# A change to a kernel

A Trainium2 kernel in raw Bass. Each change is traced through the code before it is run; then its result is given, and at the end why.

## The inputs

The reference program's inputs, by name, type and shape:

~~~text
x: float32 [128, 128, 128]
adj: float32 [128, 128, 128]
nodemask: float32 [128, 128]
L0_gnn_alpha: float32 [1]
L0_gnn_W: float32 [128, 128]
L0_gnn_b: float32 [128]
L1_gnn_weight: float32 [5, 128, 128]
L1_gnn_w_ih: float32 [384, 128]
L1_gnn_w_hh: float32 [384, 128]
L1_gnn_b_ih: float32 [384]
L1_gnn_b_hh: float32 [384]
~~~

## The kernel

This version passes the check below. Parts that the changes do not touch are left out, as marked.

~~~python
from contextlib import ExitStack
import concourse.bass as bass
from concourse import mybir
P = 128
QUADS = 4
BATCH = 4
COLS = BATCH * P
MESSAGE_SCALE = 1024.0
EPS = 1e-5
F32 = mybir.dt.float32
F32R = mybir.dt.float32r
F16 = mybir.dt.float16
ALU = mybir.AluOpType
ACT = mybir.ActivationFunctionType
AX_X = mybir.AxisListType.X
def resnorm_graph_kernel(nc, x, adj, nodemask, alpha, w0, b0, weight, w_ih, w_hh, b_ih, b_hh, out):
    GRAPHS, NODES, FEATS = x.shape
    LAYERS = weight.shape[0]
    GATES = w_ih.shape[0] // FEATS
    assert NODES == P and FEATS == P and GRAPHS == P and GATES == 3
    NQ = GRAPHS // BATCH
    GROUPS = NQ // QUADS
    STEPS = LAYERS * QUADS
    assert GROUPS * QUADS == NQ and GROUPS % 2 == 0 and LAYERS == 5
    x_v = x.rearrange("(m b) n f -> m n b f", b=BATCH)
    adj_v = adj.rearrange("(m b) i j -> m i b j", b=BATCH)
    out_v = out.rearrange("(m b) n f -> m n b f", b=BATCH)
    with ExitStack() as ctx:
        def sb(name, shape, dt=F32):
            return ctx.enter_context(nc.sbuf_tensor(name, shape, dt))
        def sem(name):
            return ctx.enter_context(nc.semaphore(name))
# ... lines 33 to 39 left out
        alpha_col = sb("alpha_col", [P, 1])
        b0_rows = sb("b0_rows", [P, P])
# ... lines 42 to 49 left out
        bias_rz = sb("bias_rz", [P, 2])
        eps_tile = sb("eps_tile", [P, BATCH])
        minus_half = sb("minus_half", [P, BATCH])
        adj_raw = sb("adj_raw", [P, 2, COLS])
        x_raw = sb("x_raw", [P, 2, COLS])
        deg_sum = sb("deg_sum", [P, BATCH])
        deg = sb("deg", [P, BATCH])
        d_inv = sb("d_inv", [P, 2, BATCH])
        xd = sb("xd", [P, COLS])
        normT = sb("normT", [P, COLS])
        convT = sb("convT", [P, COLS])
        y0 = sb("y0", [P, COLS])
        s0 = sb("s0", [P, 2, COLS])
        adj01 = sb("adj01", [P, 2, QUADS, COLS], F16)
        x1 = sb("x1", [P, 2, QUADS, COLS])
        stats0 = sb("stats0", [P, BATCH, 6])
        mv0 = sb("mv0", [P, 2, BATCH, 2])
        ve0 = sb("ve0", [P, 2, BATCH])
        rstd0 = sb("rstd0", [P, 2, BATCH])
        shift0 = sb("shift0", [P, 2, BATCH])
        h = sb("h", [P, QUADS, COLS])
        h_hi = sb("h_hi", [P, QUADS, COLS], F32R)
        h_lo = sb("h_lo", [P, QUADS, COLS], F32R)
# ... lines 73 to 80 left out
        diff = sb("diff", [P, COLS])
        w = sb("w", [P, QUADS, COLS])
        stats1 = sb("stats1", [P, BATCH, 6])
        mv1 = sb("mv1", [P, 2, BATCH, 2])
        ve1 = sb("ve1", [P, 2, BATCH])
        rstd1 = sb("rstd1", [P, 2, BATCH])
        shift1 = sb("shift1", [P, 2, BATCH])
        names = ("ps_t", "ps_agg", "ps_r", "ps_z", "ps_in", "ps_hn", "ps_a", "ps_b")
        ps_t, ps_agg, ps_r, ps_z, ps_in, ps_hn, ps_a, ps_b = (
            ctx.enter_context(nc.psum_tensor(name, [P, COLS], F32)) for name in names)
# ... lines 91 to 103 left out
        msg_mm = sem("msg_mm")
        msg_hi_set = sem("msg_hi_set")
        msg_lo_set = sem("msg_lo_set")
        adj_in = [sem(f"adj_in{i}") for i in range(2)]
        x_in = [sem(f"x_in{i}") for i in range(2)]
        deg_sum_done = sem("deg_sum_done")
        deg_done = sem("deg_done")
        adj01_done = sem("adj01_done")
        d_inv_done = sem("d_inv_done")
        xd_done = sem("xd_done")
        adjT_mm = sem("adjT_mm")
        normT_done = sem("normT_done")
        conv_mm = sem("conv_mm")
        convT_done = sem("convT_done")
        lin_mm = sem("lin_mm")
        y0_done = sem("y0_done")
        s0_done = sem("s0_done")
        mv0_done = sem("mv0_done")
        ve0_done = sem("ve0_done")
        rstd0_done = sem("rstd0_done")
        shift0_done = sem("shift0_done")
        x1_done = sem("x1_done")
# ... lines 126 to 148 left out
        mv1_done = sem("mv1_done")
        ve1_done = sem("ve1_done")
        rstd1_done = sem("rstd1_done")
        shift1_done = sem("shift1_done")
        out_done = sem("out_done")
        stored = [sem(f"stored{q}") for q in range(QUADS)]
        block = ctx.enter_context(nc.Block())
        def quad_cols(b):
            return slice(b * P, (b + 1) * P)
        def by_graph(ap):
            return ap.rearrange("p (b c) -> p b c", b=BATCH)
        def wait(engine, semaphore, count):
            if not isinstance(count, int) or count > 0:
                engine.wait_ge(semaphore, count)
        def over_groups(engine, group):
            group(-1, 1, False, False, True)
            group(0, 0, False, True, True)
            with engine.Fori(0, (GROUPS - 2) // 2) as i:
                group(2 * i + 1, 1, True, True, True)
                group(2 * i + 2, 0, True, True, True)
            group(GROUPS - 1, 1, True, True, False)
            group(GROUPS, 0, True, False, False)
        def there(s, before, here, after):
            return before if s < 0 else here if s < STEPS else after
        def quad_at(s, phase, pace):
            k, rest = divmod(s - phase, pace)
            return k if rest == 0 and 0 <= k < QUADS else None
        DEGREE, SCALE, SPREAD, LINEAR, RESIDUAL, STATS, RSTD, NORMED = range(8)
        def next_at(s, phase, here):
            return quad_at(s, phase, QUADS if here else 2)
        LAST_STATS, LAST_RSTD, LAST_NORMED = 2, 3, 4
        def last_at(s, phase, here):
            return quad_at(s, phase, QUADS) if here else quad_at(s, phase - LAST_STATS, 1)
        def adjT_bank(here):
            return ps_a if here else ps_in
        MSG_BANKS = (ps_z, ps_t, ps_r, ps_agg, ps_hn)
        def first_group(before, here):
            return not before and here
        def setup_slot(s, before, here):
            return not before and not here and s == 3
        @block.sync
        def _(sp):
            def load(m, even_odd):
                wait(sp, adjT_mm, m - 1)
                wait(sp, adj01_done, m - 1)
                sp.dma_start(by_graph(adj_raw[:, even_odd, :]), adj_v[m]).then_inc(adj_in[even_odd], 16)
                wait(sp, s0_done, m - 1)
                sp.dma_start(by_graph(x_raw[:, even_odd, :]), x_v[m]).then_inc(x_in[even_odd], 16)
            def store(m, q):
                wait(sp, out_done, m + 1)
                sp.dma_start(out_v[m], by_graph(w[:, q, :])).then_inc(stored[q], 16)
            behind = 2 * QUADS + 1
            for m in range(behind):
                load(m, m % 2)
            rounds = (NQ - behind) // QUADS
            with sp.Fori(0, rounds) as i:
                for k in range(QUADS):
                    load(QUADS * i + behind + k, (behind + k) % 2)
                    store(QUADS * i + k, k)
            for m in range(behind + rounds * QUADS, NQ):
                load(m, m % 2)
                store(m - behind, (m - behind) % QUADS)
            for m in range(NQ - behind, NQ):
                store(m, m % QUADS)
            for q in range(QUADS):
                sp.wait_ge(stored[q], 16 * GROUPS)
        @block.tensor
        def _(pe):
            pe.wait_ge(ident_set, 2)
            pe.wait_ge(first_in, 16 * 4)
            for i, a in enumerate((w0_in, mask_in, bias_in)):
                last = nc.tensor.transpose(ps_z[:, quad_cols(i)], a[:], ident[:])
            last.then_inc(misc_turned, 1)
            def message_weights():
                pe.wait_ge(weights_in, 16 * 3)
                turns = [(ps_r, g, w_ih_in[:, g, :]) for g in range(GATES)]
                turns += [(ps_hn, g, w_hh_in[:, g, :]) for g in range(GATES)]
                turns += [(ps_hn, GATES, weight_in[:, LAYERS - 1, :])]
                turns += [(ps_agg, l, weight_in[:, l, :]) for l in range(LAYERS - 1)]
                for bank, i, a in turns:
                    last = nc.tensor.transpose(bank[:, quad_cols(i)], a, ident[:])
                last.then_inc(weights_turned, 1)
                pe.wait_ge(misc_set, 1)
                pe.wait_ge(turned_set, 3)
                pe.wait_ge(w_hh_lo_set, 1)
                for l, bank in enumerate(MSG_BANKS):
                    nc.tensor.matmul(bank[:, 0:GATES * P], weightT[:, l, :], w_ihT[:], start=True, stop=True)\
                        .then_inc(msg_mm, 1)
            def product(bank, weights, moving, start, stop):
                (w_hi, w_lo), (m_hi, m_lo) = weights, moving
                nc.tensor.matmul(bank[:], w_lo, m_hi, start=start, stop=False)
                nc.tensor.matmul(bank[:], w_hi, m_lo, start=False, stop=False)
                return nc.tensor.matmul(bank[:], w_hi, m_hi, start=False, stop=stop)
            def group(g, par, before, here, after):
                for s in range(STEPS):
# ... lines 244 to 248 left out
                    def w_state(gate):
                        return w_hh_hi[:, quad_cols(gate)], w_hh_lo[:, quad_cols(gate)]
                    def w_msgs(gate):
                        return msg_hi[:, l, quad_cols(gate)], msg_lo[:, l, quad_cols(gate)]
                    if setup_slot(s, before, here):
                        message_weights()
                    if here:
                        if first_group(before, here) and s == 0:
# ... lines 257 to 280 left out
                    if after and k is not None:
                        m = QUADS * (g + 1) + k
                        wait(pe, xd_done, m + 1)
                        wait(pe, normT_done, m + 1)
                        wait(pe, convT_done, m)
                        if before:
                            wait(pe, w_done, QUADS * g)
                        for b in range(BATCH):
                            last = nc.tensor.matmul(ps_b[:, quad_cols(b)], xd[:, quad_cols(b)],
                                                    normT[:, quad_cols(b)], start=True, stop=True)
                        last.then_inc(conv_mm, 1)
                    if here:
                        wait(pe, cand_done, n)
                        product(ps_in, w_msgs(2), msgs, True, True).then_inc(in_mm, 1)
                    q2, l2 = s2 % QUADS, s2 % STEPS // QUADS
                    g2 = g + s2 // STEPS
# ... lines 297 to 303 left out
                    if there(s2, before, here, after):
# ... lines 305 to 312 left out
                        for b in range(BATCH):
                            a = x1[:, (par + s2 // STEPS) % 2, q2, quad_cols(b)] if l2 == 0 else h[:, q2, quad_cols(b)]
                            last = nc.tensor.transpose(ps_t[:, quad_cols(b)], a, ident[:])
                        last.then_inc(turn_mm, 1)
                    k = next_at(s, SCALE, here)
                    if after and k is not None:
                        m = QUADS * (g + 1) + k
                        pe.wait_ge(adj_in[k % 2], 16 * (2 * (g + 1) + k // 2 + 1))
                        wait(pe, y0_done if here else normT_done, m)
                        for b in range(BATCH):
                            last = nc.tensor.transpose(adjT_bank(here)[:, quad_cols(b)], adj_raw[:, k % 2, quad_cols(b)],
                                                       ident[:])
                        last.then_inc(adjT_mm, 1)
                    if here:
                        wait(pe, z_done, n)
                        product(ps_z, w_state(1), state, True, False)
                        product(ps_z, w_msgs(1), msgs, False, True).then_inc(z_mm, 1)
                    k = next_at(s, LINEAR, here)
                    if after and k is not None:
# ... lines 332 to 341 left out
        def _(act):
# ... lines 343 to 347 left out
            act.dma_start(w_ih_in[:], w_ih.rearrange("(g c) e -> c g e", g=GATES)).then_inc(weights_in, 16)
            act.dma_start(weight_in[:], weight.rearrange("l d e -> d l e")).then_inc(weights_in, 16)
            act.dma_start(w_hh_in[:], w_hh.rearrange("(g c) e -> c g e", g=GATES)).then_inc(weights_in, 16)
            def message_weights():
                act.wait_ge(weights_turned, 1)
                nc.scalar.activation(w_ihT[:], ps_r[:, 0:GATES * P], ACT.Copy).then_inc(turned_set, 1)
                nc.scalar.activation(w_hh_hi[:], ps_hn[:, 0:GATES * P], ACT.Copy).then_inc(w_hh_hi_set, 1)
                nc.scalar.activation(weightT[:, 0:LAYERS - 1, :].rearrange("p l d -> p (l d)"), ps_agg[:],
                                     ACT.Copy).then_inc(turned_set, 1)
                act.wait_ge(w_hh_lo_set, 1)
                nc.scalar.activation(weightT[:, LAYERS - 1, :], ps_hn[:, GATES * P:], ACT.Copy)\
                    .then_inc(turned_set, 1)
                for l, bank in enumerate(MSG_BANKS):
                    act.wait_ge(msg_mm, l + 1)
                    nc.scalar.activation(msg_hi[:, l, :], bank[:, 0:GATES * P], ACT.Copy,
                                         scale=1.0 / MESSAGE_SCALE).then_inc(msg_hi_set, 1)
            def group(g, par, before, here, after):
                for s in range(STEPS):
# ... lines 366 to 371 left out
                    def normed(graphs):
                        last0 = last1 = None
                        for b in graphs:
                            if k0 is not None:
                                wait(act, shift0_done, QUADS * (g + 1) + k0 + 1)
                                last0 = nc.scalar.activation(
                                    x1[:, 1 - par, k0, quad_cols(b)], s0[:, k0 % 2, quad_cols(b)], ACT.Identity,
                                    bias=shift0[:, k0 % 2, b:b + 1], scale=rstd0[:, k0 % 2, b:b + 1])
                            if k1 is not None:
                                wait(act, shift1_done, QUADS * (g - 1) + k1 + 1)
                                last1 = nc.scalar.activation(
                                    w[:, k1, quad_cols(b)], w[:, k1, quad_cols(b)], ACT.Identity,
                                    bias=shift1[:, k1 % 2, b:b + 1], scale=rstd1[:, k1 % 2, b:b + 1])
                        return last0, last1
                    if setup_slot(s, before, here):
                        message_weights()
                    if first_group(before, here) and s == 0:
                        act.wait_ge(biases_set, 1)
# ... lines 390 to 440 left out
        def _(dve):
            dve.wait_ge(misc_turned, 1)
            nc.vector.tensor_copy(miscT[:].rearrange("p i c -> p (i c)"), ps_z[:, 0:3 * P]).then_inc(misc_set, 1)
            dve.wait_ge(misc_set, 1)
            nc.vector.tensor_tensor(bias_rz[:], biasT[:, 0:2], biasT[:, GATES:GATES + 2], ALU.add)\
                .then_inc(biases_set, 1)
            dve.wait_ge(scalars_in, 16 * 2)
            def message_weights():
                dve.wait_ge(w_hh_hi_set, 1)
                nc.vector.tensor_tensor(w_hh_lo[:], ps_hn[:, 0:GATES * P], w_hh_hi[:].bitcast(F32), ALU.subtract)\
                    .then_inc(w_hh_lo_set, 1)
                for l, bank in enumerate(MSG_BANKS):
                    dve.wait_ge(msg_hi_set, l + 1)
                    nc.vector.scalar_tensor_tensor(msg_lo[:, l, :], bank[:, 0:GATES * P], 1.0 / MESSAGE_SCALE,
                                                   msg_hi[:, l, :].bitcast(F32), ALU.mult, ALU.subtract)\
                        .then_inc(msg_lo_set, 1)
            def norm_stats(src, stats, mv, mv_sem):
                for b in range(BATCH):
                    nc.vector.bn_stats(stats[:, b, :], src[:, quad_cols(b)])
                dve.drain()
                for b in range(BATCH):
                    last = nc.vector.bn_aggr(mv[:, b, :], stats[:, b, :])
                last.then_inc(mv_sem, 1)
            def group(g, par, before, here, after):
                for s in range(STEPS):
                    n = STEPS * g + s
                    s2, s1 = s + 2, s + 1
                    q2, l2 = s2 % QUADS, s2 % STEPS // QUADS
                    g2 = g + s2 // STEPS
                    par2 = (par + s2 // STEPS) % 2
                    if setup_slot(s, before, here):
                        message_weights()
                    k = next_at(s, NORMED, here)
                    if after and k is not None:
                        wait(dve, rstd0_done, QUADS * (g + 1) + k + 1)
                        nc.vector.scalar_tensor_tensor(shift0[:, k % 2, :], mv0[:, k % 2, :, 0], -1.0,
                                                       rstd0[:, k % 2, :], ALU.mult, ALU.mult)\
                            .then_inc(shift0_done, 1)
                    k = last_at(s, LAST_NORMED, here)
                    if before and k is not None:
                        wait(dve, rstd1_done, QUADS * (g - 1) + k + 1)
                        nc.vector.scalar_tensor_tensor(shift1[:, k % 2, :], mv1[:, k % 2, :, 0], -1.0,
                                                       rstd1[:, k % 2, :], ALU.mult, ALU.mult)\
                            .then_inc(shift1_done, 1)
                    if here:
                        wait(dve, hn_mm, n + 1)
# ... lines 487 to 506 left out
                    if l2 == 0 and (before if s2 < STEPS else here):
# ... lines 508 to 512 left out
                        for b in range(BATCH):
                            last = nc.vector.scalar_tensor_tensor(
                                w[:, q2, quad_cols(b)], ps_b[:, quad_cols(b)], maskT[:, bass.ds(BATCH * m + b, 1)],
                                x1[:, 1 - par2, q2, quad_cols(b)], ALU.mult, ALU.add)
                        last.then_inc(w_done, 1)
                    k = next_at(s, RESIDUAL, here)
                    if after and k is not None:
                        m = QUADS * (g + 1) + k
                        wait(dve, lin_mm, m + 1)
                        for b in range(BATCH):
                            last = nc.vector.scalar_tensor_tensor(y0[:, quad_cols(b)], ps_a[:, quad_cols(b)],
                                                                  d_inv[:, k % 2, b:b + 1], b0_rows[:], ALU.mult, ALU.add)
                        last.then_inc(y0_done, 1)
                        wait(dve, y0_done, m + 1)
                        dve.wait_ge(x_in[k % 2], 16 * (2 * (g + 1) + k // 2 + 1))
                        wait(dve, x1_done, m - 1)
                        nc.vector.scalar_tensor_tensor(s0[:, k % 2, :], y0[:], 0.0, x_raw[:, k % 2, :], ALU.max, ALU.add)\
                            .then_inc(s0_done, 1)
                    k = next_at(s, SCALE, here)
                    if after and k is not None:
                        m = QUADS * (g + 1) + k
                        wait(dve, adjT_mm, m + 1)
                        wait(dve, conv_mm, m)
                        nc.vector.scalar_tensor_tensor(
                            by_graph(normT[:]), by_graph(adjT_bank(here)[:]), alpha_col[:],
                            ident[:].unsqueeze(1).to_broadcast([P, BATCH, P]), ALU.mult, ALU.add)\
                            .then_inc(normT_done, 1)
                    k = next_at(s, STATS, here)
                    if after and k is not None:
                        wait(dve, s0_done, QUADS * (g + 1) + k + 1)
                        wait(dve, mv0_done, QUADS * (g + 1) + k)
                        norm_stats(s0[:, k % 2, :], stats0, mv0[:, k % 2, :, :], mv0_done)
                    k = last_at(s, LAST_STATS, here)
                    if before and k is not None:
                        if k > 0:
                            dve.wait_ge(mv1_done, QUADS * (g - 1) + k)
                        norm_stats(w[:, k, :], stats1, mv1[:, k % 2, :, :], mv1_done)
                    k = next_at(s, DEGREE, here)
                    if after and k is not None:
                        m = QUADS * (g + 1) + k
                        dve.wait_ge(adj_in[k % 2], 16 * (2 * (g + 1) + k // 2 + 1))
                        wait(dve, deg_done, m)
                        nc.vector.reduce_sum(deg_sum[:], by_graph(adj_raw[:, k % 2, :]), axis=AX_X)\
                            .then_inc(deg_sum_done, 1)
                        wait(dve, d_inv_done, m)
                        wait(dve, deg_sum_done, m + 1)
                        nc.vector.tensor_scalar(deg[:], deg_sum[:], alpha_col[:], 1.0, ALU.mult, ALU.add)\
                            .then_inc(deg_done, 1)
                    k = next_at(s, SPREAD, here)
                    if after and k is not None:
                        wait(dve, agg_mm, STEPS * g)
                        nc.vector.tensor_scalar(adj01[:, 1 - par, k, :], adj_raw[:, k % 2, :], 0.0, None,
                                                ALU.not_equal).then_inc(adj01_done, 1)
            over_groups(dve, group)
        @block.gpsimd
        def _(pool):
            nc.gpsimd.memset(bias_in[:], 0.0).then_inc(bias_zeroed, 1)
            nc.gpsimd.memset(ident[:], 0.0).then_inc(ident_set, 1)
            pool.wait_ge(ident_set, 1)
            nc.gpsimd.affine_select(out=ident[:], in_=ident[:], compare_op=ALU.not_equal, fill=1.0, base=0,
                                    pattern=[[-1, P]], channel_multiplier=1).then_inc(ident_set, 1)
            pool.dma_start(alpha_col[:], alpha.rearrange("(a n) -> a n", a=1).to_broadcast([P, 1]))\
                .then_inc(scalars_in, 16)
            pool.dma_start(b0_rows[:], b0.rearrange("(a n) -> a n", a=1).to_broadcast([P, P])).then_inc(scalars_in, 16)
            nc.gpsimd.memset(eps_tile[:], EPS).then_inc(consts_set, 1)
            nc.gpsimd.memset(minus_half[:], -0.5).then_inc(consts_set, 1)
            pool.wait_ge(consts_set, 2)
            def norm_scale(mv, mv_sem, ve, ve_sem, rstd, rstd_sem, m, even_odd):
                wait(pool, mv_sem, m + 1)
                nc.gpsimd.tensor_tensor(ve[:, even_odd, :], mv[:, even_odd, :, 1], eps_tile[:], ALU.add)\
                    .then_inc(ve_sem, 1)
                wait(pool, ve_sem, m + 1)
                nc.gpsimd.tensor_tensor(rstd[:, even_odd, :], ve[:, even_odd, :], minus_half[:], ALU.pow)\
                    .then_inc(rstd_sem, 1)
            def group(g, par, before, here, after):
                for s in range(STEPS):
                    n = STEPS * g + s
                    s1 = s + 1
                    if there(s - 1, before, here, after):
                        wait(pool, n_done, n)
                        wait(pool, h_done, n - 1)
                        nc.gpsimd.tensor_tensor(diff[:], h[:, (s - 1) % QUADS, :], n_gate[:, (s - 1) % 2, :],
                                                ALU.subtract).then_inc(diff_done, 1)
                        wait(pool, diff_done, n)
                        wait(pool, z_done, n)
                        nc.gpsimd.tensor_tensor(diff[:], diff[:], z_gate[:], ALU.mult).then_inc(zdiff_done, 1)
                    if there(s1, before, here, after):
                        wait(pool, h_hi_done, n + 2)
                        nc.gpsimd.tensor_tensor(h_lo[:, s1 % QUADS, :], h[:, s1 % QUADS, :], h_hi[:, s1 % QUADS, :].bitcast(F32),
                                                ALU.subtract).then_inc(h_lo_done, 1)
                    k = next_at(s, SCALE, here)
                    if after and k is not None:
                        m = QUADS * (g + 1) + k
                        wait(pool, deg_done, m + 1)
                        wait(pool, y0_done, m - 1)
                        nc.gpsimd.tensor_tensor(d_inv[:, k % 2, :], deg[:], minus_half[:], ALU.pow).then_inc(d_inv_done, 1)
                    k = next_at(s, SPREAD, here)
                    if after and k is not None:
                        m = QUADS * (g + 1) + k
                        wait(pool, d_inv_done, m + 1)
                        pool.wait_ge(x_in[k % 2], 16 * (2 * (g + 1) + k // 2 + 1))
                        wait(pool, conv_mm, m)
                        nc.gpsimd.tensor_tensor(by_graph(xd[:]), by_graph(x_raw[:, k % 2, :]),
                                                d_inv[:, k % 2, :].unsqueeze(2).to_broadcast([P, BATCH, P]),
                                                ALU.mult).then_inc(xd_done, 1)
                    k = next_at(s, RSTD, here)
                    if after and k is not None:
                        m = QUADS * (g + 1) + k
                        wait(pool, x1_done, m - 1)
                        norm_scale(mv0, mv0_done, ve0, ve0_done, rstd0, rstd0_done, m, k % 2)
                    k = last_at(s, LAST_RSTD, here)
                    if before and k is not None:
                        m = QUADS * (g - 1) + k
                        if k >= 2:
                            wait(pool, out_done, m - 1)
                        norm_scale(mv1, mv1_done, ve1, ve1_done, rstd1, rstd1_done, m, k % 2)
            over_groups(pool, group)
_INS = ["x", "adj", "nodemask", "L0_gnn_alpha", "L0_gnn_W", "L0_gnn_b", "L1_gnn_weight", "L1_gnn_w_ih",
        "L1_gnn_w_hh", "L1_gnn_b_ih", "L1_gnn_b_hh"]
def kernel(**inputs):
# ... lines 633 to 638 left out
    for name in _INS:
        a = _np.ascontiguousarray(inputs[name])
        arrays[f"in_{name}_dram"] = a
        args.append(nc.dram_tensor(f"in_{name}_dram", a.shape, _mybir.dt.from_np(a.dtype), kind="ExternalInput").ap())
    shape = inputs["x"].shape
    args.append(nc.dram_tensor("out_dram", shape, _mybir.dt.float32, kind="ExternalOutput").ap())
# ... lines 645 to 648 left out
~~~

## The check

Each version is built for the chip and then run in the instruction-level simulator with its race detector on. The run must end, and the outputs must be finite and agree with the reference within bounds. A version can fail by a data race, a semaphore race, a deadlock, NaN or inf, wrong values, a read of memory that it has not written, or a refusal by the build. The simulator fills memory that was never written with NaN and refuses most reads of bytes that still belong to an earlier tile. The race detector takes semaphore waits and drains, with what follows from them, as order. Queue order serves between TensorE's matmuls and transposes, except in the row-tile case below; on another engine it does not order a compute instruction's write after an earlier compute instruction's read, whatever the distance. It also counts as data races, when nothing orders them, two engines on one PSUM bank and 32-partition quadrant, reads included; two matmuls from different row tiles of one tiling mode into one bank and quadrant; and two Pool instructions in which different Q7 cores both read or both write the same 16 partitions, the cores being counted from each operand's start partition. A wait on an engine's compute instruction covers its earlier compute instructions. Most reads of SBUF or PSUM bytes last written under another tensor's name are refused, padding included.

## Change 1, to the kernel above

~~~diff
--- before.py
+++ after.py
@@ -50,23 +50,23 @@
         bias_rz = sb("bias_rz", [P, 2])
         eps_tile = sb("eps_tile", [P, BATCH])
         minus_half = sb("minus_half", [P, BATCH])
-        adj_raw = sb("adj_raw", [P, 2, COLS])
-        x_raw = sb("x_raw", [P, 2, COLS])
+        adj_raw = sb("adj_raw", [P, QUADS, COLS])
+        x_raw = sb("x_raw", [P, QUADS, COLS])
         deg_sum = sb("deg_sum", [P, BATCH])
         deg = sb("deg", [P, BATCH])
-        d_inv = sb("d_inv", [P, 2, BATCH])
-        xd = sb("xd", [P, COLS])
-        normT = sb("normT", [P, COLS])
+        d_inv = sb("d_inv", [P, QUADS, BATCH])
+        xd = sb("xd", [P, 2, COLS])
+        normT = sb("normT", [P, 2, COLS])
         convT = sb("convT", [P, COLS])
         y0 = sb("y0", [P, COLS])
-        s0 = sb("s0", [P, 2, COLS])
+        s0 = sb("s0", [P, QUADS, COLS])
         adj01 = sb("adj01", [P, 2, QUADS, COLS], F16)
         x1 = sb("x1", [P, 2, QUADS, COLS])
         stats0 = sb("stats0", [P, BATCH, 6])
-        mv0 = sb("mv0", [P, 2, BATCH, 2])
-        ve0 = sb("ve0", [P, 2, BATCH])
-        rstd0 = sb("rstd0", [P, 2, BATCH])
-        shift0 = sb("shift0", [P, 2, BATCH])
+        mv0 = sb("mv0", [P, QUADS, BATCH, 2])
+        ve0 = sb("ve0", [P, QUADS, BATCH])
+        rstd0 = sb("rstd0", [P, QUADS, BATCH])
+        shift0 = sb("shift0", [P, QUADS, BATCH])
         h = sb("h", [P, QUADS, COLS])
         h_hi = sb("h_hi", [P, QUADS, COLS], F32R)
         h_lo = sb("h_lo", [P, QUADS, COLS], F32R)
@@ -81,10 +81,10 @@
         diff = sb("diff", [P, COLS])
         w = sb("w", [P, QUADS, COLS])
         stats1 = sb("stats1", [P, BATCH, 6])
-        mv1 = sb("mv1", [P, 2, BATCH, 2])
-        ve1 = sb("ve1", [P, 2, BATCH])
-        rstd1 = sb("rstd1", [P, 2, BATCH])
-        shift1 = sb("shift1", [P, 2, BATCH])
+        mv1 = sb("mv1", [P, QUADS, BATCH, 2])
+        ve1 = sb("ve1", [P, QUADS, BATCH])
+        rstd1 = sb("rstd1", [P, QUADS, BATCH])
+        shift1 = sb("shift1", [P, QUADS, BATCH])
         names = ("ps_t", "ps_agg", "ps_r", "ps_z", "ps_in", "ps_hn", "ps_a", "ps_b")
         ps_t, ps_agg, ps_r, ps_z, ps_in, ps_hn, ps_a, ps_b = (
             ctx.enter_context(nc.psum_tensor(name, [P, COLS], F32)) for name in names)
@@ -104,8 +104,8 @@
         msg_mm = sem("msg_mm")
         msg_hi_set = sem("msg_hi_set")
         msg_lo_set = sem("msg_lo_set")
-        adj_in = [sem(f"adj_in{i}") for i in range(2)]
-        x_in = [sem(f"x_in{i}") for i in range(2)]
+        adj_in = [sem(f"adj_in{q}") for q in range(QUADS)]
+        x_in = [sem(f"x_in{q}") for q in range(QUADS)]
         deg_sum_done = sem("deg_sum_done")
         deg_done = sem("deg_done")
         adj01_done = sem("adj01_done")
@@ -174,8 +174,10 @@
             k, rest = divmod(s - phase, pace)
             return k if rest == 0 and 0 <= k < QUADS else None
         DEGREE, SCALE, SPREAD, LINEAR, RESIDUAL, STATS, RSTD, NORMED = range(8)
+        FIRST_L0 = STEPS - QUADS - NORMED
+        TURN_SLOT, MESSAGE_SLOT = FIRST_L0 + 3, FIRST_L0 + 6
         def next_at(s, phase, here):
-            return quad_at(s, phase, QUADS if here else 2)
+            return quad_at(s, phase, QUADS) if here else quad_at(s, phase + FIRST_L0, 1)
         LAST_STATS, LAST_RSTD, LAST_NORMED = 2, 3, 4
         def last_at(s, phase, here):
             return quad_at(s, phase, QUADS) if here else quad_at(s, phase - LAST_STATS, 1)
@@ -184,29 +186,29 @@
         MSG_BANKS = (ps_z, ps_t, ps_r, ps_agg, ps_hn)
         def first_group(before, here):
             return not before and here
-        def setup_slot(s, before, here):
-            return not before and not here and s == 3
+        def setup_slot(s, slot, before, here):
+            return not before and not here and s == slot
         @block.sync
         def _(sp):
-            def load(m, even_odd):
-                wait(sp, adjT_mm, m - 1)
-                wait(sp, adj01_done, m - 1)
-                sp.dma_start(by_graph(adj_raw[:, even_odd, :]), adj_v[m]).then_inc(adj_in[even_odd], 16)
-                wait(sp, s0_done, m - 1)
-                sp.dma_start(by_graph(x_raw[:, even_odd, :]), x_v[m]).then_inc(x_in[even_odd], 16)
+            def load(m, k):
+                wait(sp, adjT_mm, m - QUADS + 1)
+                wait(sp, adj01_done, m - QUADS + 1)
+                sp.dma_start(by_graph(adj_raw[:, k, :]), adj_v[m]).then_inc(adj_in[k], 16)
+                wait(sp, s0_done, m - QUADS + 1)
+                sp.dma_start(by_graph(x_raw[:, k, :]), x_v[m]).then_inc(x_in[k], 16)
             def store(m, q):
                 wait(sp, out_done, m + 1)
                 sp.dma_start(out_v[m], by_graph(w[:, q, :])).then_inc(stored[q], 16)
-            behind = 2 * QUADS + 1
+            behind = 3 * QUADS - 1
             for m in range(behind):
-                load(m, m % 2)
+                load(m, m % QUADS)
             rounds = (NQ - behind) // QUADS
             with sp.Fori(0, rounds) as i:
                 for k in range(QUADS):
-                    load(QUADS * i + behind + k, (behind + k) % 2)
+                    load(QUADS * i + behind + k, (behind + k) % QUADS)
                     store(QUADS * i + k, k)
             for m in range(behind + rounds * QUADS, NQ):
-                load(m, m % 2)
+                load(m, m % QUADS)
                 store(m - behind, (m - behind) % QUADS)
             for m in range(NQ - behind, NQ):
                 store(m, m % QUADS)
@@ -219,7 +221,7 @@
             for i, a in enumerate((w0_in, mask_in, bias_in)):
                 last = nc.tensor.transpose(ps_z[:, quad_cols(i)], a[:], ident[:])
             last.then_inc(misc_turned, 1)
-            def message_weights():
+            def turn_weights():
                 pe.wait_ge(weights_in, 16 * 3)
                 turns = [(ps_r, g, w_ih_in[:, g, :]) for g in range(GATES)]
                 turns += [(ps_hn, g, w_hh_in[:, g, :]) for g in range(GATES)]
@@ -228,6 +230,7 @@
                 for bank, i, a in turns:
                     last = nc.tensor.transpose(bank[:, quad_cols(i)], a, ident[:])
                 last.then_inc(weights_turned, 1)
+            def message_weights():
                 pe.wait_ge(misc_set, 1)
                 pe.wait_ge(turned_set, 3)
                 pe.wait_ge(w_hh_lo_set, 1)
@@ -250,7 +253,9 @@
                         return w_hh_hi[:, quad_cols(gate)], w_hh_lo[:, quad_cols(gate)]
                     def w_msgs(gate):
                         return msg_hi[:, l, quad_cols(gate)], msg_lo[:, l, quad_cols(gate)]
-                    if setup_slot(s, before, here):
+                    if setup_slot(s, TURN_SLOT, before, here):
+                        turn_weights()
+                    if setup_slot(s, MESSAGE_SLOT, before, here):
                         message_weights()
                     if here:
                         if first_group(before, here) and s == 0:
@@ -286,8 +291,8 @@
                         if before:
                             wait(pe, w_done, QUADS * g)
                         for b in range(BATCH):
-                            last = nc.tensor.matmul(ps_b[:, quad_cols(b)], xd[:, quad_cols(b)],
-                                                    normT[:, quad_cols(b)], start=True, stop=True)
+                            last = nc.tensor.matmul(ps_b[:, quad_cols(b)], xd[:, k % 2, quad_cols(b)],
+                                                    normT[:, k % 2, quad_cols(b)], start=True, stop=True)
                         last.then_inc(conv_mm, 1)
                     if here:
                         wait(pe, cand_done, n)
@@ -317,10 +322,10 @@
                     k = next_at(s, SCALE, here)
                     if after and k is not None:
                         m = QUADS * (g + 1) + k
-                        pe.wait_ge(adj_in[k % 2], 16 * (2 * (g + 1) + k // 2 + 1))
+                        pe.wait_ge(adj_in[k], 16 * (g + 2))
                         wait(pe, y0_done if here else normT_done, m)
                         for b in range(BATCH):
-                            last = nc.tensor.transpose(adjT_bank(here)[:, quad_cols(b)], adj_raw[:, k % 2, quad_cols(b)],
+                            last = nc.tensor.transpose(adjT_bank(here)[:, quad_cols(b)], adj_raw[:, k, quad_cols(b)],
                                                        ident[:])
                         last.then_inc(adjT_mm, 1)
                     if here:
@@ -348,7 +353,7 @@
             act.dma_start(w_ih_in[:], w_ih.rearrange("(g c) e -> c g e", g=GATES)).then_inc(weights_in, 16)
             act.dma_start(weight_in[:], weight.rearrange("l d e -> d l e")).then_inc(weights_in, 16)
             act.dma_start(w_hh_in[:], w_hh.rearrange("(g c) e -> c g e", g=GATES)).then_inc(weights_in, 16)
-            def message_weights():
+            def turn_weights():
                 act.wait_ge(weights_turned, 1)
                 nc.scalar.activation(w_ihT[:], ps_r[:, 0:GATES * P], ACT.Copy).then_inc(turned_set, 1)
                 nc.scalar.activation(w_hh_hi[:], ps_hn[:, 0:GATES * P], ACT.Copy).then_inc(w_hh_hi_set, 1)
@@ -357,6 +362,7 @@
                 act.wait_ge(w_hh_lo_set, 1)
                 nc.scalar.activation(weightT[:, LAYERS - 1, :], ps_hn[:, GATES * P:], ACT.Copy)\
                     .then_inc(turned_set, 1)
+            def message_weights():
                 for l, bank in enumerate(MSG_BANKS):
                     act.wait_ge(msg_mm, l + 1)
                     nc.scalar.activation(msg_hi[:, l, :], bank[:, 0:GATES * P], ACT.Copy,
@@ -375,15 +381,17 @@
                             if k0 is not None:
                                 wait(act, shift0_done, QUADS * (g + 1) + k0 + 1)
                                 last0 = nc.scalar.activation(
-                                    x1[:, 1 - par, k0, quad_cols(b)], s0[:, k0 % 2, quad_cols(b)], ACT.Identity,
-                                    bias=shift0[:, k0 % 2, b:b + 1], scale=rstd0[:, k0 % 2, b:b + 1])
+                                    x1[:, 1 - par, k0, quad_cols(b)], s0[:, k0, quad_cols(b)], ACT.Identity,
+                                    bias=shift0[:, k0, b:b + 1], scale=rstd0[:, k0, b:b + 1])
                             if k1 is not None:
                                 wait(act, shift1_done, QUADS * (g - 1) + k1 + 1)
                                 last1 = nc.scalar.activation(
                                     w[:, k1, quad_cols(b)], w[:, k1, quad_cols(b)], ACT.Identity,
-                                    bias=shift1[:, k1 % 2, b:b + 1], scale=rstd1[:, k1 % 2, b:b + 1])
+                                    bias=shift1[:, k1, b:b + 1], scale=rstd1[:, k1, b:b + 1])
                         return last0, last1
-                    if setup_slot(s, before, here):
+                    if setup_slot(s, TURN_SLOT, before, here):
+                        turn_weights()
+                    if setup_slot(s, MESSAGE_SLOT, before, here):
                         message_weights()
                     if first_group(before, here) and s == 0:
                         act.wait_ge(biases_set, 1)
@@ -445,10 +453,11 @@
             nc.vector.tensor_tensor(bias_rz[:], biasT[:, 0:2], biasT[:, GATES:GATES + 2], ALU.add)\
                 .then_inc(biases_set, 1)
             dve.wait_ge(scalars_in, 16 * 2)
-            def message_weights():
+            def turn_weights():
                 dve.wait_ge(w_hh_hi_set, 1)
                 nc.vector.tensor_tensor(w_hh_lo[:], ps_hn[:, 0:GATES * P], w_hh_hi[:].bitcast(F32), ALU.subtract)\
                     .then_inc(w_hh_lo_set, 1)
+            def message_weights():
                 for l, bank in enumerate(MSG_BANKS):
                     dve.wait_ge(msg_hi_set, l + 1)
                     nc.vector.scalar_tensor_tensor(msg_lo[:, l, :], bank[:, 0:GATES * P], 1.0 / MESSAGE_SCALE,
@@ -468,19 +477,21 @@
                     q2, l2 = s2 % QUADS, s2 % STEPS // QUADS
                     g2 = g + s2 // STEPS
                     par2 = (par + s2 // STEPS) % 2
-                    if setup_slot(s, before, here):
+                    if setup_slot(s, TURN_SLOT, before, here):
+                        turn_weights()
+                    if setup_slot(s, MESSAGE_SLOT, before, here):
                         message_weights()
                     k = next_at(s, NORMED, here)
                     if after and k is not None:
                         wait(dve, rstd0_done, QUADS * (g + 1) + k + 1)
-                        nc.vector.scalar_tensor_tensor(shift0[:, k % 2, :], mv0[:, k % 2, :, 0], -1.0,
-                                                       rstd0[:, k % 2, :], ALU.mult, ALU.mult)\
+                        nc.vector.scalar_tensor_tensor(shift0[:, k, :], mv0[:, k, :, 0], -1.0,
+                                                       rstd0[:, k, :], ALU.mult, ALU.mult)\
                             .then_inc(shift0_done, 1)
                     k = last_at(s, LAST_NORMED, here)
                     if before and k is not None:
                         wait(dve, rstd1_done, QUADS * (g - 1) + k + 1)
-                        nc.vector.scalar_tensor_tensor(shift1[:, k % 2, :], mv1[:, k % 2, :, 0], -1.0,
-                                                       rstd1[:, k % 2, :], ALU.mult, ALU.mult)\
+                        nc.vector.scalar_tensor_tensor(shift1[:, k, :], mv1[:, k, :, 0], -1.0,
+                                                       rstd1[:, k, :], ALU.mult, ALU.mult)\
                             .then_inc(shift1_done, 1)
                     if here:
                         wait(dve, hn_mm, n + 1)
@@ -515,54 +526,57 @@
                                 w[:, q2, quad_cols(b)], ps_b[:, quad_cols(b)], maskT[:, bass.ds(BATCH * m + b, 1)],
                                 x1[:, 1 - par2, q2, quad_cols(b)], ALU.mult, ALU.add)
                         last.then_inc(w_done, 1)
-                    k = next_at(s, RESIDUAL, here)
-                    if after and k is not None:
-                        m = QUADS * (g + 1) + k
+                    def residual(k):
+                        m = QUADS * (g + 1) + k
+                        wait(dve, s0_done, m)
                         wait(dve, lin_mm, m + 1)
                         for b in range(BATCH):
                             last = nc.vector.scalar_tensor_tensor(y0[:, quad_cols(b)], ps_a[:, quad_cols(b)],
-                                                                  d_inv[:, k % 2, b:b + 1], b0_rows[:], ALU.mult, ALU.add)
+                                                                  d_inv[:, k, b:b + 1], b0_rows[:], ALU.mult, ALU.add)
                         last.then_inc(y0_done, 1)
                         wait(dve, y0_done, m + 1)
-                        dve.wait_ge(x_in[k % 2], 16 * (2 * (g + 1) + k // 2 + 1))
-                        wait(dve, x1_done, m - 1)
-                        nc.vector.scalar_tensor_tensor(s0[:, k % 2, :], y0[:], 0.0, x_raw[:, k % 2, :], ALU.max, ALU.add)\
+                        dve.wait_ge(x_in[k], 16 * (g + 2))
+                        wait(dve, x1_done, m - QUADS + 1)
+                        nc.vector.scalar_tensor_tensor(s0[:, k, :], y0[:], 0.0, x_raw[:, k, :], ALU.max, ALU.add)\
                             .then_inc(s0_done, 1)
-                    k = next_at(s, SCALE, here)
-                    if after and k is not None:
+                    def scale(k):
                         m = QUADS * (g + 1) + k
                         wait(dve, adjT_mm, m + 1)
-                        wait(dve, conv_mm, m)
+                        wait(dve, conv_mm, m - 1)
                         nc.vector.scalar_tensor_tensor(
-                            by_graph(normT[:]), by_graph(adjT_bank(here)[:]), alpha_col[:],
+                            by_graph(normT[:, k % 2, :]), by_graph(adjT_bank(here)[:]), alpha_col[:],
                             ident[:].unsqueeze(1).to_broadcast([P, BATCH, P]), ALU.mult, ALU.add)\
                             .then_inc(normT_done, 1)
-                    k = next_at(s, STATS, here)
-                    if after and k is not None:
+                    def statistics(k):
                         wait(dve, s0_done, QUADS * (g + 1) + k + 1)
                         wait(dve, mv0_done, QUADS * (g + 1) + k)
-                        norm_stats(s0[:, k % 2, :], stats0, mv0[:, k % 2, :, :], mv0_done)
-                    k = last_at(s, LAST_STATS, here)
-                    if before and k is not None:
-                        if k > 0:
-                            dve.wait_ge(mv1_done, QUADS * (g - 1) + k)
-                        norm_stats(w[:, k, :], stats1, mv1[:, k % 2, :, :], mv1_done)
-                    k = next_at(s, DEGREE, here)
-                    if after and k is not None:
-                        m = QUADS * (g + 1) + k
-                        dve.wait_ge(adj_in[k % 2], 16 * (2 * (g + 1) + k // 2 + 1))
+                        norm_stats(s0[:, k, :], stats0, mv0[:, k, :, :], mv0_done)
+                    def degree(k):
+                        m = QUADS * (g + 1) + k
+                        dve.wait_ge(adj_in[k], 16 * (g + 2))
                         wait(dve, deg_done, m)
-                        nc.vector.reduce_sum(deg_sum[:], by_graph(adj_raw[:, k % 2, :]), axis=AX_X)\
+                        nc.vector.reduce_sum(deg_sum[:], by_graph(adj_raw[:, k, :]), axis=AX_X)\
                             .then_inc(deg_sum_done, 1)
                         wait(dve, d_inv_done, m)
                         wait(dve, deg_sum_done, m + 1)
                         nc.vector.tensor_scalar(deg[:], deg_sum[:], alpha_col[:], 1.0, ALU.mult, ALU.add)\
                             .then_inc(deg_done, 1)
-                    k = next_at(s, SPREAD, here)
-                    if after and k is not None:
+                    def pattern(k):
                         wait(dve, agg_mm, STEPS * g)
-                        nc.vector.tensor_scalar(adj01[:, 1 - par, k, :], adj_raw[:, k % 2, :], 0.0, None,
+                        nc.vector.tensor_scalar(adj01[:, 1 - par, k, :], adj_raw[:, k, :], 0.0, None,
                                                 ALU.not_equal).then_inc(adj01_done, 1)
+                    pieces = [(RESIDUAL, residual), (SCALE, scale), (STATS, statistics), (DEGREE, degree),
+                              (SPREAD, pattern)]
+                    if after:
+                        for phase, piece in pieces:
+                            k = next_at(s, phase, here)
+                            if k is not None:
+                                piece(k)
+                    k = last_at(s, LAST_STATS, here)
+                    if before and k is not None:
+                        if k > 0:
+                            dve.wait_ge(mv1_done, QUADS * (g - 1) + k)
+                        norm_stats(w[:, k, :], stats1, mv1[:, k, :, :], mv1_done)
             over_groups(dve, group)
         @block.gpsimd
         def _(pool):
@@ -577,12 +591,12 @@
             nc.gpsimd.memset(eps_tile[:], EPS).then_inc(consts_set, 1)
             nc.gpsimd.memset(minus_half[:], -0.5).then_inc(consts_set, 1)
             pool.wait_ge(consts_set, 2)
-            def norm_scale(mv, mv_sem, ve, ve_sem, rstd, rstd_sem, m, even_odd):
+            def norm_scale(mv, mv_sem, ve, ve_sem, rstd, rstd_sem, m, k):
                 wait(pool, mv_sem, m + 1)
-                nc.gpsimd.tensor_tensor(ve[:, even_odd, :], mv[:, even_odd, :, 1], eps_tile[:], ALU.add)\
+                nc.gpsimd.tensor_tensor(ve[:, k, :], mv[:, k, :, 1], eps_tile[:], ALU.add)\
                     .then_inc(ve_sem, 1)
                 wait(pool, ve_sem, m + 1)
-                nc.gpsimd.tensor_tensor(rstd[:, even_odd, :], ve[:, even_odd, :], minus_half[:], ALU.pow)\
+                nc.gpsimd.tensor_tensor(rstd[:, k, :], ve[:, k, :], minus_half[:], ALU.pow)\
                     .then_inc(rstd_sem, 1)
             def group(g, par, before, here, after):
                 for s in range(STEPS):
@@ -600,32 +614,30 @@
                         wait(pool, h_hi_done, n + 2)
                         nc.gpsimd.tensor_tensor(h_lo[:, s1 % QUADS, :], h[:, s1 % QUADS, :], h_hi[:, s1 % QUADS, :].bitcast(F32),
                                                 ALU.subtract).then_inc(h_lo_done, 1)
+                    k = next_at(s, SPREAD, here)
+                    if after and k is not None:
+                        m = QUADS * (g + 1) + k
+                        wait(pool, d_inv_done, m + 1)
+                        pool.wait_ge(x_in[k], 16 * (g + 2))
+                        wait(pool, conv_mm, m - 1)
+                        nc.gpsimd.tensor_tensor(by_graph(xd[:, k % 2, :]), by_graph(x_raw[:, k, :]),
+                                                d_inv[:, k, :].unsqueeze(2).to_broadcast([P, BATCH, P]),
+                                                ALU.mult).then_inc(xd_done, 1)
                     k = next_at(s, SCALE, here)
                     if after and k is not None:
                         m = QUADS * (g + 1) + k
                         wait(pool, deg_done, m + 1)
-                        wait(pool, y0_done, m - 1)
-                        nc.gpsimd.tensor_tensor(d_inv[:, k % 2, :], deg[:], minus_half[:], ALU.pow).then_inc(d_inv_done, 1)
-                    k = next_at(s, SPREAD, here)
-                    if after and k is not None:
-                        m = QUADS * (g + 1) + k
-                        wait(pool, d_inv_done, m + 1)
-                        pool.wait_ge(x_in[k % 2], 16 * (2 * (g + 1) + k // 2 + 1))
-                        wait(pool, conv_mm, m)
-                        nc.gpsimd.tensor_tensor(by_graph(xd[:]), by_graph(x_raw[:, k % 2, :]),
-                                                d_inv[:, k % 2, :].unsqueeze(2).to_broadcast([P, BATCH, P]),
-                                                ALU.mult).then_inc(xd_done, 1)
+                        wait(pool, y0_done, m - QUADS + 1)
+                        nc.gpsimd.tensor_tensor(d_inv[:, k, :], deg[:], minus_half[:], ALU.pow).then_inc(d_inv_done, 1)
                     k = next_at(s, RSTD, here)
                     if after and k is not None:
                         m = QUADS * (g + 1) + k
-                        wait(pool, x1_done, m - 1)
-                        norm_scale(mv0, mv0_done, ve0, ve0_done, rstd0, rstd0_done, m, k % 2)
+                        wait(pool, x1_done, m - QUADS + 1)
+                        norm_scale(mv0, mv0_done, ve0, ve0_done, rstd0, rstd0_done, m, k)
                     k = last_at(s, LAST_RSTD, here)
                     if before and k is not None:
                         m = QUADS * (g - 1) + k
-                        if k >= 2:
-                            wait(pool, out_done, m - 1)
-                        norm_scale(mv1, mv1_done, ve1, ve1_done, rstd1, rstd1_done, m, k % 2)
+                        norm_scale(mv1, mv1_done, ve1, ve1_done, rstd1, rstd1_done, m, k)
             over_groups(pool, group)
 _INS = ["x", "adj", "nodemask", "L0_gnn_alpha", "L0_gnn_W", "L0_gnn_b", "L1_gnn_weight", "L1_gnn_w_ih",
         "L1_gnn_w_hh", "L1_gnn_b_ih", "L1_gnn_b_hh"]
~~~

### Trace

1. The hunks in order:
- Buffers: adj_raw, x_raw, d_inv, s0, mv0/ve0/rstd0/shift0 and mv1/ve1/rstd1/shift1 go from 2 slots to QUADS; xd and normT go from 1 slot to 2.
- Semaphores: adj_in and x_in become 4 each.
- Schedule: FIRST_L0, TURN_SLOT, MESSAGE_SLOT; next_at outside `here` has pace 1.
- setup_slot takes a slot.
- sync: load waits on m-QUADS+1, and behind becomes 3*QUADS-1.
- PE, ACT, DVE: message_weights is split into turn_weights and message_weights; indices follow the new slots.
- DVE: the pieces become functions, residual gains `wait(dve, s0_done, m)`, and the last statistics move behind the pieces.
- Pool: SPREAD comes before SCALE, counts are relaxed, and the out_done wait goes.

2. Constants: STEPS=20, NQ=32, GROUPS=8, so FIRST_L0=20-4-7=9, TURN_SLOT=12, MESSAGE_SLOT=15. In the prologue (g=-1, m=k) the slots are DEGREE 9..12, SCALE 10..13, SPREAD 11..14, LINEAR 12..15, RESIDUAL 13..16, STATS 14..17, RSTD 15..18, NORMED 16..19. All four quads fit. Inside `here` the phases remain at phase+4k.

3. Does the prologue deadlock? Slot 10: PE transposes adjT 0, Pool makes d_inv 0 after deg_done 1, DVE makes normT 0, then degree(1) waits d_inv_done 1. Slot 11: Pool makes xd 0, then d_inv 1 on deg_done 2, which DVE gave in slot 10. DVE degree(2) waits d_inv_done 2, from that same Pool slot. Slot 13: DVE residual(0) needs lin_mm 1 from PE slot 12; scale(3) needs adjT_mm 4 and conv_mm 2 from PE slot 13. PE's conv 2 in slot 14 needs xd_done 3 (Pool slot 13, conv_mm 1) and normT_done 3 (DVE slot 12). Every wait points to an earlier slot, or to an earlier place in a slot with no way back. Slot 19: shift0 for k=3 needs rstd0_done 4 (Pool slot 18), which needs mv0_done 4 (DVE slot 17).

4. Setup chain. In slot 12 PE turns first, ACT copies, DVE subtracts after w_hh_hi_set, and ACT waits w_hh_lo_set before its last copy of ps_hn; no two engines share that bank unordered. Slot 15 matmuls wait turned_set 3 and w_hh_lo_set. With the move, the `pe.wait_ge(misc_set, 1)` in message_weights, which used to precede the first LINEAR, now comes three slots after it. Is miscT then unordered for PE? conv 0 on PE has waited normT_done 1, a DVE instruction after the miscT copy, and a wait covers earlier instructions. Closed.

5. ps_t is a message bank in slot 15 and PE transposes x1 into it in slot 18. The transposes need x1 of quad 0. ACT writes that in slot 16, after its msg_hi reads, upon shift0_done 1, which DVE issues after its msg_lo reads. The chain through x1 covers both readers; the exact PE wait is in left-out lines.

6. Loads. behind=11, rounds=(32-11)//4=5. m=0..10 load first; then load 11 goes to slot (11+0)%4=3 and store 0. Load m=4 waits adjT_mm 1, adj01_done 1, s0_done 1: the slot's previous tenant is m=0. Degree's read precedes the pattern on DVE, so adj01_done covers it. The xd read of x_raw is covered through conv, LINEAR, y0 and s0. Middle: load 12 waits s0_done 9 (group 1, s=4); store 1 waits out of m=1 (group 1, s=8). Group 2 first needs m=12 at s=0, later than both. Tail: load(31, 3), store(20, 0), then stores 21..31. No cycle.

7. Input counts: m=4(g+1)+k is transfer g+2 of slot k, and the waits read 16*(g+2). The next DMA on that semaphore begins only after the consumers have passed, so no other increment can satisfy the wait. As the Trainium skill's DMA page asks, in-flight buffers each have their own semaphore.

8. L0 slots. normT and xd of m overwrite m-2: conv_mm m-1 means conv m-2 ended. d_inv waits y0_done m-3, covering m-4; its xd reader lies behind conv and y0. s0 waits x1_done m-3. shift0, rstd0, mv0 and ve0 of m-4 are all read before x1 of m-4, directly or by chain, and both DVE residual and Pool RSTD wait it. y0 is single: in the prologue residual(1) now precedes statistics(0), and the new `wait(dve, s0_done, m)` orders it. ps_in is rewritten after normT_done m; group 0's first in-product follows conv 3, which waited normT_done 4.

9. Removed `wait(pool, out_done, m - 1)`. rstd1 slot k of m overwrites m-4's, read by ACT for the output. Does anything order Pool behind it? Pool waits mv1_done m+1; the statistics read w slot k, rewritten by DVE for m. That slot was last read by the store of m-4, which followed out_done. The wait of DVE on stored is in left-out lines, but w itself needs it against the store. The same chain guards shift1 and mv1.

10. Moved last statistics. In `here` they run at s=2+4k, where only SPREAD shares the slot; pattern waits agg_mm of the previous group, independent of them. stats1 keeps its mv1_done wait.

11. Left-out ACT and PE lines: convT is single, and if conv k+1 came before LINEAR k on PE in one slot, conv_mm would not cover LINEAR's read. Whether ACT's copy waits lin_mm is not printed; likewise LINEAR's wait for y0 in ps_a. The old prologue already needed an explicit order for ps_a, since LINEAR 1 had no other cover; for convT the old order could have sufficed without one. This stays open.

12. Space: adj_raw, x_raw and s0 grow 4096 bytes each, xd and normT 2048 each: 16 KiB per partition plus small pieces. The printed tensors come to roughly 80 KiB before that, against about 208 KiB on the skill's SBUF page; the full total cannot be formed. The operands are the same kinds as before, at partition 0, and the new slots are written under their own names before any read.

13. Forecast: no printed line shows a fault. The riskiest new access is Pool's rstd1 write without out_done, closed by mv1_done behind the store chain; the remaining doubt is convT's unseen wait, which would be a data race. A pass is the likelier result.

Verdict before the run: it passes the check (chance of passing: 74 in 100).

### Result

The version passed the check.

## Why change 1 passed

A near version failed with a data race:

~~~text
RaceCondition: Single-core race (core 0)
WRITE(y0) without proper synchronization with prior op READ(y0) which is DVE instruction #26, but this WRITE is only synchronized with DVE instructions through #25.
Prior Instruction I-6296 : DVE TensorScalarPtr wait:S[x_in0]>=16 out=[dt.float32@s0_set:[[2048, 128], [1, 512]]] in=[dt.float32@y0_set:[[512, 128], [1, 512]], 0, dt.float32@x_raw_set:[[2048, 128], [1, 512]]] op0=AluOpType.max reverse0=False op1=AluOpType.add reverse1=False apply_transpose=False is_tensor_scalar_addr=False is_scalar_tensor_tensor=True is_tensor_tensor_scan=False negate_second_output=False  update:S[s0_done]++1
[cut]
~~~

From that version to this one (the hunks that bear on the fault; 16 others are left out):

~~~diff
--- before.py
+++ after.py
@@ -518,7 +527,7 @@
                                 x1[:, 1 - par2, q2, quad_cols(b)], ALU.mult, ALU.add)
                         last.then_inc(w_done, 1)
-                    k = next_at(s, RESIDUAL, here)
-                    if after and k is not None:
-                        m = QUADS * (g + 1) + k
+                    def residual(k):
+                        m = QUADS * (g + 1) + k
+                        wait(dve, s0_done, m)
                         wait(dve, lin_mm, m + 1)
                         for b in range(BATCH):
~~~

The near version broke at the single buffer `y0`. `next_at` now uses pace 1 outside `here`. In the prologue, residual(0) falls in slot 13. Slot 14 then runs residual(1) before statistics(0), because RESIDUAL precedes STATS in the DVE order. Residual(1) rewrites `y0`, which the `s0` instruction of residual(0) read.

The new `wait(dve, s0_done, m)` at the head of `residual` covers that read. For m=1 it asks for one increment, which the `s0` instruction gives.

The near version lacked this line. Its message names the prior reader: DVE #26, waiting `S[x_in0]>=16`, incrementing `s0_done`, hence quad 0. The write was ordered only through #25, likely the last `y0` write that `wait(dve, y0_done, m + 1)` covers. The writer is not named; it is likely residual(1).

The rule comes from the check: DVE queue order does not order a write after an earlier read.

The kernel before the change had pace 2. Residual was at slots 4 and 6, with statistics(0) at slot 5, whose `wait(dve, s0_done, QUADS * (g + 1) + k + 1)` covered the read before the next write. Inside `here`, statistics still runs one slot after each residual and at least three before the next.

The trace in hindsight. Step 8 decided it: it saw that residual(1) now precedes statistics(0) and that the added wait orders the single `y0`.

Step 13 named the `rstd1` write as riskiest, but the near run broke at `y0`.

Step 3 (conv's phase), step 4 (the first use of miscT), step 5 (the PE wait before the x1 transposes), step 9 (the wait on `stored`) and step 11 (convT and `ps_a`) rested on left-out lines. The pass settles the convT and `ps_a` doubt for this checker: no race was reported there. It does not print the lines that order them, and it settles nothing about the chip (not run).

To carry over. When a software pipeline's pace is tightened so that a stage repeats before its successor has run, check each single-slot buffer for the wait that covered its last read; on DVE under this check, queue order does not replace it.
